# A change to a kernel

A Trainium2 kernel in raw Bass. Each change is traced through the code before it is run; then its result is given, and at the end why.

## The inputs

From the reference program:

~~~python
kernel_name = 'mk_adj_resnorm_d2_adj_r2_c0c3eb'
_drawn_inputs = setup_inputs
def setup_inputs(seed: int=0):
    np.random.seed(seed)
    _w = jnp.asarray
    def _rec_inputs():
        import jax
        import jax.numpy as jnp
        _gk = jax.random.key(seed)
        x = -8.776e-05 + 1 * jax.random.normal(jax.random.fold_in(_gk, 1), (4096, 128), jnp.float32)
        _a = jax.random.bernoulli(jax.random.fold_in(_gk, 2), 0.000976562, (4096, 4096))
        _a = jnp.logical_or(_a, jnp.eye(4096, dtype=bool))
        _af = _a.astype(jnp.float32)
        _af = _af * jax.random.uniform(jax.random.fold_in(_gk, 3), (4096, 4096), jnp.float32, 0.05, 1)
        adj = _af
        return (x, adj)
    x, adj = _rec_inputs()
    def _L0_gnn_setup():
        import jax, jax.numpy as jnp
        import numpy as np
        N = 10000
        D = 128
        F = 128
        K = F // 8
        key = jax.random.key(seed)
        k1, k2, k3, k4, k5 = jax.random.split(key, 5)
        h = jax.random.normal(k1, (N, D), dtype=jnp.float32)
        adj = jax.random.uniform(k2, (N, N), dtype=jnp.float32)
        W1 = jax.random.normal(k3, (D, K), dtype=jnp.float32) * 0.05
        W2 = jax.random.normal(k4, (K, D, F), dtype=jnp.float32) * 0.05
        b = jax.random.normal(k5, (K, F), dtype=jnp.float32) * 0.05
        return {'h': h, 'adj': adj, 'W1': W1, 'W2': W2, 'b': b}
    _L0_gnn_all = _L0_gnn_setup()
    _L0_gnn_in = {k: v for k, v in _L0_gnn_all.items() if k in ('W1', 'W2', 'b')}
    del _L0_gnn_all
    def _L1_gnn_setup():
        import jax, jax.numpy as jnp
        import numpy as np
        N = 4096
        D = 128
        CUTOFF = 1.0
        MU = 1.0
        SIGMA = 0.5
        def sensitivity(r, mu, sigma):
            return jnp.exp(-(1.0 / r - 1.0 / mu) ** 2 / (2.0 * sigma * sigma))
        key = jax.random.key(seed)
        k_z, k_d, k_w = jax.random.split(key, 3)
        z = jax.random.normal(k_z, (N, D), dtype=jnp.float32)
        dist_matrix = jax.random.uniform(k_d, (N, N), dtype=jnp.float32) * 2.0 + 0.05
        W = jax.random.normal(k_w, (D, D), dtype=jnp.float32)
        B = jnp.zeros((D,), dtype=jnp.float32)
        return {'z': z, 'dist_matrix': dist_matrix, 'W': W, 'B': B}
    _L1_gnn_all = _L1_gnn_setup()
    _L1_gnn_in = {k: v for k, v in _L1_gnn_all.items() if k in ('W', 'B')}
    del _L1_gnn_all
    return {'x': x, 'adj': adj, 'L0_gnn_W1': _L0_gnn_in['W1'], 'L0_gnn_W2': _L0_gnn_in['W2'], 'L0_gnn_b': _L0_gnn_in['b'], 'L1_gnn_W': _L1_gnn_in['W'], 'L1_gnn_B': _L1_gnn_in['B']}
def setup_inputs(seed=0):
    import zlib
    import numpy as np
    out = dict(_drawn_inputs(seed))
    spreads = {'L1_gnn_B': (0.0, 0.592)}
    factors = {}
    for name, (base, spread) in spreads.items():
        noise = np.random.default_rng([zlib.crc32(name.encode()), seed]).standard_normal(out[name].shape)
        drawn = base * np.exp(spread * noise) if base else spread * noise
        out[name] = jnp.asarray(drawn.astype(out[name].dtype))
    for name, factor in factors.items():
        out[name] = (out[name] * factor).astype(out[name].dtype)
    return out
~~~

## The kernel

This version passes the check below.

~~~python
from contextlib import ExitStack
import concourse.bass as bass
from concourse import mybir
F32 = mybir.dt.float32
F32R = mybir.dt.float32r
ALU = mybir.AluOpType
ACT = mybir.ActivationFunctionType
P = 128
CH = 4
BW = CH * P
EPS = 1e-5
TINY = 2.0 ** -60
ROW_RING = 4
WT_RING = 8
LATE_SLOTS = 2
L1_BANKS = 4
HW_BANKS = (4, 2)
COL_LAG = 12
SPLIT = (1, 3, 5, 7)
SPLIT_FIRST = (3, 5, 7)
SPLIT_LEAD = 2
DVE_SQUARED = (1, 3, 5, 6, 7)
FIRST_EVEN = 6
LAST_EVEN = 58
LAST_STEPS = (66, 67, 69, 70, 72, 73)
def at_least(engine, semaphore, count):
    if count > 0:
        engine.wait_ge(semaphore, count)
def block_of(tensor, index):
    return tensor[:, bass.ds(index * BW, BW)]
def flat(tile):
    return tile.rearrange("p c n -> p (c n)")
def gnn_kernel(nc, adjT, xT, W1, W1T, W2, b0, W, B, outT):
    NB = adjT.shape[0]
    K = W1.shape[1]
    D = xT.shape[0]
    N = NB * BW
    KG = CH
    QUARTERS = K // KG
    HALF = CH // 2
    GROUPS = HALF * QUARTERS
    STEPS = HALF * K
    FOLDS = HALF * (K.bit_length() - 1)
    TILES = NB * NB
    assert D == P and xT.shape[1] == N and HALF == 2 and NB == WT_RING
    def exp_step(m):
        if m < FIRST_EVEN:
            return 2 * m
        return m + COL_LAG - 5 if m < LAST_EVEN else LAST_STEPS[m - LAST_EVEN]
    def is_split(i):
        return i % NB in (SPLIT if i >= NB else SPLIT_FIRST)
    def on_dve(m):
        if m < FIRST_EVEN or m >= LAST_EVEN:
            return m >= LAST_EVEN
        return m % NB in DVE_SQUARED
    split_tiles = [i for i in range(TILES) if is_split(i)]
    dve_tiles = [m for m in range(TILES) if on_dve(m)]
    act_tiles = [m for m in range(TILES) if not on_dve(m)]
    STEP_COUNT = TILES + COL_LAG + 1
    masks_at = {}
    exps_at = {}
    for m in range(TILES):
        masks_at.setdefault(exp_step(m) - 1, []).append(m)
        exps_at.setdefault(exp_step(m), []).append(m)
    with ExitStack() as ctx:
        def sb(name, shape, dt=F32, stack=ctx):
            return stack.enter_context(nc.sbuf_tensor(name, shape, dt))
        def psum(name, shape, stack=ctx):
            return stack.enter_context(nc.psum_tensor(name, shape, F32))
        def sem(name):
            return ctx.enter_context(nc.semaphore(name))
        x0 = sb("x0", [P, NB * CH, P])
        if SPLIT:
            x0_hi = sb("x0_hi", [P, len(SPLIT) * CH, P], F32R)
            x0_lo = sb("x0_lo", [P, len(SPLIT) * CH, P], F32R)
        sumT = sb("sumT", [P, N])
        row_in = [sb(f"row_in_{s}", [P, CH, BW]) for s in range(ROW_RING)]
        wt = [sb(f"wt_{s}", [P, CH, BW]) for s in range(WT_RING - LATE_SLOTS)]
        x_row = sb("x_row", [P, 2, BW])
        W_sb = sb("W_sb", [P, P])
        W1_sb = sb("W1_sb", [P, K])
        W1T_sb = sb("W1T_sb", [K, P])
        b0_sb = sb("b0_sb", [K, P])
        W1b = sb("W1b", [P, P])
        B_sb = sb("B_sb", [P, CH, P])
        mean_w = sb("mean_w", [P, P])
        centre_w = sb("centre_w", [P, P])
        with ExitStack() as first:
            W2_in = sb("W2_in", [P, K, P], F32, first)
            W2_hi = sb("W2_hi", [P, K, P], F32R, first)
            W2_lo = sb("W2_lo", [P, K, P], F32R, first)
            x_in = sb("x_in", [P, 2, BW], F32, first)
            x_hi = sb("x_hi", [P, 2, BW], F32R, first)
            x_lo = sb("x_lo", [P, 2, BW], F32R, first)
            prods = sb("prods", [P, HALF, K, P], F32, first)
            node = sb("node", [P, 2, CH, K], F32, first)
            part_acc = sb("part_acc", [P, HALF, P], F32, first)
        if SPLIT:
            adj_hi = [sb(f"adj_hi_{s}", [P, CH, BW], F32R) for s in range(2)]
            adj_lo = [sb(f"adj_lo_{s}", [P, CH, BW], F32R) for s in range(2)]
        wt += [sb(f"wt_{s}", [P, CH, BW]) for s in range(WT_RING - LATE_SLOTS, WT_RING)]
        y = sb("y", [P, BW])
        sq = sb("sq", [P, 2, BW])
        rstd = sb("rstd", [P, 2, BW])
        x1T = y
        msg = sb("msg", [P, 2, CH, P])
        acc_ps = psum("acc_ps", [P, 2, BW])
        node_ps = [acc_ps[:, s, 0:CH * K] for s in range(2)]
        with ExitStack() as first:
            hw_ps = [psum(f"hw_ps_{half}", [P, banks, KG, P], first) for half, banks in enumerate(HW_BANKS)]
        l1_ps = psum("l1_ps", [P, L1_BANKS, BW])
        yc_ps = psum("yc_ps", [P, BW])
        var_ps = psum("var_ps", [P, BW])
        w1b_ps = var_ps[:, 0:P]
        msg_ps = var_ps.rearrange("p (c f) -> p c f", f=P)
        yc2_ps = [acc_ps[:, j % 2, :] if j < NB - 2 else l1_ps[:, j % 2, :] for j in range(NB)]
        var2_ps = [yc_ps, var_ps]
        const_in = sem("const_in")
        w1_in = sem("w1_in")
        w2_in = [sem(f"w2_in_{q}") for q in range(QUARTERS)]
        x_in_sem = [sem(f"x_in_{s}") for s in range(2)]
        x_row_in = [sem(f"x_row_in_{s}") for s in range(2)]
        row_tile_in = [sem(f"row_tile_in_{s}") for s in range(ROW_RING)]
        wt_in = [sem(f"wt_in_{s}") for s in range(WT_RING)]
        mean_w_filled = sem("mean_w_filled")
        centre_w_filled = sem("centre_w_filled")
        w1b_made = sem("w1b_made")
        w1b_copied = sem("w1b_copied")
        w2_hi_made = sem("w2_hi_made")
        w2_lo_made = sem("w2_lo_made")
        x_hi_made = sem("x_hi_made")
        x_lo_made = sem("x_lo_made")
        node_made = sem("node_made")
        node_copied = sem("node_copied")
        hw_made = [sem(f"hw_made_{h}") for h in range(2)]
        prods_made = sem("prods_made")
        fold_step = sem("fold_step")
        sum_step = sem("sum_step")
        x0_hi_made = sem("x0_hi_made")
        x0_lo_made = sem("x0_lo_made")
        adj_hi_made = sem("adj_hi_made")
        adj_lo_made = sem("adj_lo_made")
        row_tile_done = sem("row_tile_done")
        acc_done = sem("acc_done")
        y_made = sem("y_made")
        yc_made = sem("yc_made")
        sq_made = sem("sq_made")
        var_made = sem("var_made")
        ln_var_made = sem("ln_var_made")
        rstd_made = sem("rstd_made")
        x1_made = sem("x1_made")
        x1_added = sem("x1_added")
        msg_made = sem("msg_made")
        msg_copied = sem("msg_copied")
        mask_made = sem("mask_made")
        ln_made = sem("ln_made")
        inv_made = sem("inv_made")
        dve_square_made = sem("dve_square_made")
        act_square_made = sem("act_square_made")
        wts_made = sem("wts_made")
        col_tile_done = sem("col_tile_done")
        sum_added = sem("sum_added")
        yc2_made = sem("yc2_made")
        sq2_made = sem("sq2_made")
        var2_made = sem("var2_made")
        ln_var2_made = sem("ln_var2_made")
        rstd2_made = sem("rstd2_made")
        out_made = sem("out_made")
        out_stored = sem("out_stored")
        CONSTS = 4 * 16
        block = ctx.enter_context(nc.Block())
        def load_W2(queue, q):
            ks = slice(q * KG, (q + 1) * KG)
            queue.dma_start(W2_in[:, ks, :], W2[:, ks, :]).then_inc(w2_in[q], 16)
        @block.sync
        def _(sp):
            def load_row_tile(i):
                before = i - ROW_RING
                if before >= 0 and is_split(before):
                    sp.wait_ge(adj_lo_made, split_tiles.index(before) + 1)
                elif before >= 0:
                    sp.wait_ge(row_tile_done, before + 1)
                sp.dma_start(row_in[i % ROW_RING][:, :, :], adjT[i // NB, i % NB]).then_inc(row_tile_in[i % ROW_RING], 16)
            def load_wt(t):
                at_least(sp, col_tile_done, t - WT_RING + 1)
                sp.dma_start(wt[t % WT_RING][:, :, :], adjT[t % NB, t // NB]).then_inc(wt_in[t % WT_RING], 16)
            def load_x_row(r):
                at_least(sp, y_made, r - 1)
                sp.dma_start(x_row[:, r % 2, :], block_of(xT, r)).then_inc(x_row_in[r % 2], 16)
            def load_x(g):
                at_least(sp, x_lo_made, g - 1)
                at_least(sp, node_made, g - 1)
                sp.dma_start(x_in[:, g % 2, :], block_of(xT, g)).then_inc(x_in_sem[g % 2], 16)
            load_x(0)
            for q in range(1, QUARTERS):
                load_W2(sp, q)
            load_x(1)
            sp.dma_start(W1T_sb[:, :], W1T).then_inc(const_in, 16)
            sp.dma_start(b0_sb[:, :], b0).then_inc(const_in, 16)
            sp.dma_start(W_sb[:, :], W).then_inc(const_in, 16)
            sp.dma_start(B_sb[:, :, :], B).then_inc(const_in, 16)
            load_x_row(0)
            for g in (2, 3):
                load_x(g)
            for i in range(ROW_RING):
                load_row_tile(i)
            for t in range(WT_RING - LATE_SLOTS):
                load_wt(t)
            for g in range(4, NB):
                load_x(g)
            sp.wait_ge(sum_step, NB * STEPS)
            sp.wait_ge(fold_step, NB * FOLDS)
            for t in range(WT_RING - LATE_SLOTS, WT_RING):
                load_wt(t)
            for i in range(TILES + COL_LAG):
                if i % NB == 1 and i // NB + 1 < NB:
                    load_x_row(i // NB + 1)
                if i + ROW_RING < TILES:
                    load_row_tile(i + ROW_RING)
                t = i - COL_LAG
                if t >= 0 and t + WT_RING < TILES:
                    load_wt(t + WT_RING)
            for j in range(NB):
                sp.wait_ge(out_made, j + 1)
                sp.dma_start(block_of(outT, j), block_of(sumT, j)).then_inc(out_stored, 16)
            sp.wait_ge(out_stored, 16 * NB)
        @block.tensor
        def _(pe):
            def node_product(g):
                s = g % 2
                pe.wait_ge(x_in_sem[s], 16 * (g // 2 + 1))
                at_least(pe, node_copied, g - 1)
                for c in range(CH):
                    mm = pe.matmul(node_ps[s][:, c * K:(c + 1) * K], x_in[:, s, c * P:(c + 1) * P], W1_sb[:, :],
                                   start=True, stop=True)
                mm.then_inc(node_made, 1)
            def hidden(g):
                s = g % 2
                pe.wait_ge(x_lo_made, g + 1)
                for n in range(GROUPS):
                    for half in range(2):
                        banks = HW_BANKS[half]
                        if half == 0:
                            c, q = n % 2, n // 2
                            at_least(pe, sum_step, g * STEPS + (n - banks) // 2 * 2 * KG + 2 * KG)
                        else:
                            c, q = HALF + n // QUARTERS, n % QUARTERS
                            at_least(pe, prods_made, g * GROUPS + n + 1 - banks)
                        if g == 0:
                            pe.wait_ge(w2_lo_made, q + 1)
                        out = hw_ps[half][:, n % banks, :, :]
                        nodes = slice(c * P, (c + 1) * P)
                        ks = slice(q * KG, (q + 1) * KG)
                        pe.matmul(out, x_hi[:, s, nodes], W2_hi[:, ks, :], start=True, stop=False)
                        pe.matmul(out, x_hi[:, s, nodes], W2_lo[:, ks, :], start=False, stop=False)
                        pe.matmul(out, x_lo[:, s, nodes], W2_hi[:, ks, :], start=False,
                                  stop=True).then_inc(hw_made[half], 1)
                    if n == GROUPS // 2 - 1 and g + 1 < NB:
                        node_product(g + 1)
            def row_tile(i):
                r, g = i // NB, i % NB
                acc = acc_ps[:, r % 2, :]
                if g == 0:
                    at_least(pe, y_made, r - 1)
                if is_split(i):
                    n = split_tiles.index(i)
                    pe.wait_ge(x0_lo_made, SPLIT.index(g) + 1)
                    pe.wait_ge(adj_lo_made, n + 1)
                    hi, lo = adj_hi[n % 2], adj_lo[n % 2]
                    for c in range(CH):
                        k = SPLIT.index(g) * CH + c
                        pe.matmul(acc, x0_hi[:, k, :], hi[:, c, :], start=(g == 0 and c == 0), stop=False)
                        pe.matmul(acc, x0_hi[:, k, :], lo[:, c, :], start=False, stop=False)
                        mm = pe.matmul(acc, x0_lo[:, k, :], hi[:, c, :], start=False, stop=False)
                else:
                    if r == 0:
                        pe.wait_ge(sum_step, (g + 1) * STEPS)
                        pe.wait_ge(fold_step, (g + 1) * FOLDS)
                    pe.wait_ge(row_tile_in[i % ROW_RING], 16 * (i // ROW_RING + 1))
                    for c in range(CH):
                        mm = pe.matmul(acc, x0[:, g * CH + c, :], row_in[i % ROW_RING][:, c, :],
                                       start=(g == 0 and c == 0), stop=False)
                mm.then_inc(row_tile_done, 1)
            def node_bias(r):
                pe.wait_ge(x_row_in[r % 2], 16 * (r // 2 + 1))
                if r == 0:
                    pe.wait_ge(w1b_copied, 1)
                pe.matmul(acc_ps[:, r % 2, :], W1b[:, :], x_row[:, r % 2, :], start=False, stop=True).then_inc(acc_done, 1)
            def centre(r):
                pe.wait_ge(y_made, r + 1)
                if r == 0:
                    pe.wait_ge(centre_w_filled, 2)
                pe.matmul(yc_ps[:, :], centre_w[:, :], y[:, :], start=True, stop=True).then_inc(yc_made, 1)
            def variance(r):
                pe.wait_ge(sq_made, r + 1)
                at_least(pe, msg_copied, r)
                pe.matmul(var_ps[:, :], mean_w[:, :], sq[:, 0, :], start=True, stop=True).then_inc(var_made, 1)
            def messages(r):
                pe.wait_ge(x1_made, r + 1)
                pe.wait_ge(ln_var_made, r + 1)
                for c in range(CH):
                    mm = pe.matmul(msg_ps[:, c, :], x1T[:, c * P:(c + 1) * P], W_sb[:, :], start=True, stop=True)
                mm.then_inc(msg_made, 1)
            def col_tile(t):
                c, j = t // NB, t % NB
                if j == 0:
                    pe.wait_ge(msg_copied, c + 1)
                at_least(pe, sum_added, t - L1_BANKS + 1)
                pe.wait_ge(wts_made, t + 1)
                for k in range(CH):
                    mm = pe.matmul(l1_ps[:, t % L1_BANKS, :], msg[:, c % 2, k, :], wt[t % WT_RING][:, k, :],
                                   start=(k == 0), stop=(k == CH - 1))
                mm.then_inc(col_tile_done, 1)
            def centre2(j):
                pe.wait_ge(sum_added, TILES - NB + j + 1)
                if j < NB - 2:
                    at_least(pe, out_made, j - 1)
                pe.matmul(yc2_ps[j], centre_w[:, :], block_of(sumT, j), start=True,
                          stop=True).then_inc(yc2_made, 1)
            def variance2(j):
                pe.wait_ge(sq2_made, j + 1)
                at_least(pe, ln_var2_made, j - 1)
                pe.matmul(var2_ps[j % 2][:, :], mean_w[:, :], sq[:, j % 2, :], start=True,
                          stop=True).then_inc(var2_made, 1)
            pe.wait_ge(w1_in, 16)
            node_product(0)
            for g in range(NB):
                hidden(g)
            pe.wait_ge(const_in, CONSTS)
            pe.wait_ge(sum_step, NB * STEPS)
            pe.wait_ge(prods_made, NB * GROUPS)
            pe.matmul(w1b_ps, W1T_sb[:, :], b0_sb[:, :], start=True, stop=True).then_inc(w1b_made, 1)
            pe.wait_ge(mean_w_filled, 1)
            for i in range(STEP_COUNT + 2):
                r, g = i // NB, i % NB
                if i < TILES:
                    row_tile(i)
                    if g == NB - 1:
                        node_bias(r)
                if g == 0 and 1 <= r <= NB:
                    centre(r - 1)
                if g == 3 and 1 <= r <= NB:
                    messages(r - 1)
                t = i - COL_LAG
                if 0 <= t < TILES:
                    col_tile(t)
                if g == 1 and 1 <= r <= NB:
                    variance(r - 1)
                j = t - (TILES - NB)
                if 0 <= j - 1 < NB:
                    centre2(j - 1)
                if 0 <= j - 2 < NB:
                    variance2(j - 2)
        @block.scalar
        def _(act):
            def copy_node(g):
                s = g % 2
                act.wait_ge(node_made, g + 1)
                at_least(act, sum_step, (g - 1) * STEPS)
                at_least(act, prods_made, (g - 1) * GROUPS)
                act.activation(node[:, s, :, :], node_ps[s].rearrange("p (c k) -> p c k", k=K),
                               ACT.Copy).then_inc(node_copied, 1)
            def round_x(g):
                s = g % 2
                act.wait_ge(x_in_sem[s], 16 * (g // 2 + 1))
                for half in range(2):
                    at_least(act, hw_made[half], (g - 1) * GROUPS)
                act.activation(x_hi[:, s, :], x_in[:, s, :], ACT.Copy).then_inc(x_hi_made, 1)
            def round_x0(g):
                n = SPLIT.index(g)
                act.wait_ge(sum_step, (g + 1) * STEPS)
                act.wait_ge(fold_step, (g + 1) * FOLDS)
                act.activation(x0_hi[:, n * CH:(n + 1) * CH, :], x0[:, g * CH:(g + 1) * CH, :],
                               ACT.Copy).then_inc(x0_hi_made, 1)
            def first_stage(g):
                s = g % 2
                act.wait_ge(node_copied, g + 1)
                for n in range(GROUPS):
                    c2, q = n // QUARTERS, n % QUARTERS
                    act.wait_ge(hw_made[1], g * GROUPS + n + 1)
                    if q == 0:
                        at_least(act, fold_step, (g - 1) * FOLDS + (c2 + 1) * FOLDS // HALF)
                    for kk in range(KG):
                        k = q * KG + kk
                        op = act.activation(prods[:, c2, k, :], hw_ps[1][:, n % HW_BANKS[1], kk, :], ACT.Copy,
                                            scale=node[:, s, HALF + c2, k:k + 1])
                    op.then_inc(prods_made, 1)
                    if n == 0 and g + 1 < NB:
                        round_x(g + 1)
                    if n == GROUPS - 3 and g + 1 < NB:
                        copy_node(g + 1)
                    if n == GROUPS - 2 and g - 1 in SPLIT:
                        round_x0(g - 1)
            def take_ln(t):
                w = wt[t % WT_RING]
                act.wait_ge(mask_made, t + 1)
                act.activation(w[:, :, :], w[:, :, :], ACT.Ln, bias=TINY).then_inc(ln_made, 1)
            def take_inverse(t):
                w = wt[t % WT_RING]
                act.wait_ge(ln_made, t + 1)
                act.activation(w[:, :, :], w[:, :, :], ACT.Exp, scale=-1.0).then_inc(inv_made, 1)
            def take_square(t):
                w = wt[t % WT_RING]
                act.wait_ge(inv_made, t + 1)
                act.activation(w[:, :, :], w[:, :, :], ACT.Square, bias=-1.0).then_inc(act_square_made, 1)
            def take_exp(t):
                w = wt[t % WT_RING]
                if on_dve(t):
                    act.wait_ge(dve_square_made, dve_tiles.index(t) + 1)
                    act.activation(w[:, :, :], w[:, :, :], ACT.Exp, bias=-2.0, scale=-2.0).then_inc(wts_made, 1)
                else:
                    act.wait_ge(act_square_made, act_tiles.index(t) + 1)
                    act.activation(w[:, :, :], w[:, :, :], ACT.Exp, scale=-2.0).then_inc(wts_made, 1)
            def square(r):
                act.wait_ge(yc_made, r + 1)
                at_least(act, var_made, r)
                act.activation(sq[:, 0, :], yc_ps[:, :], ACT.Square).then_inc(sq_made, 1)
            def inverse_root(r):
                act.wait_ge(var_made, r + 1)
                at_least(act, x1_made, r)
                act.activation(rstd[:, 0, :], var_ps[:, :], ACT.Ln, bias=EPS).then_inc(ln_var_made, 1)
                act.wait_ge(ln_var_made, r + 1)
                act.activation(rstd[:, 0, :], rstd[:, 0, :], ACT.Exp, scale=-0.5).then_inc(rstd_made, 1)
            def square2(j):
                act.wait_ge(yc2_made, j + 1)
                at_least(act, var2_made, j - 1)
                act.activation(sq[:, j % 2, :], yc2_ps[j], ACT.Square).then_inc(sq2_made, 1)
            def inverse_root2(j):
                act.wait_ge(var2_made, j + 1)
                at_least(act, out_made, j - 1)
                act.activation(rstd[:, j % 2, :], var2_ps[j % 2][:, :], ACT.Ln, bias=EPS).then_inc(ln_var2_made, 1)
                act.wait_ge(ln_var2_made, j + 1)
                act.activation(rstd[:, j % 2, :], rstd[:, j % 2, :], ACT.Exp, scale=-0.5).then_inc(rstd2_made, 1)
            load_W2(act, 0)
            act.dma_start(W1_sb[:, :], W1).then_inc(w1_in, 16)
            act.preload_act_table_set("natural_log_exp_and_others")
            round_x(0)
            copy_node(0)
            for g in range(NB):
                first_stage(g)
            left = []
            for i in range(STEP_COUNT + 2):
                r, g = i // NB, i % NB
                if g == 1 and 1 <= r <= NB:
                    square(r - 1)
                if g == 2 and 1 <= r <= NB:
                    inverse_root(r - 1)
                for t in exps_at.get(i, []):
                    take_ln(t)
                    take_inverse(t)
                if i == 0 and NB - 1 in SPLIT:
                    round_x0(NB - 1)
                for t in left:
                    take_exp(t)
                left = []
                for t in exps_at.get(i, []):
                    if on_dve(t):
                        left.append(t)
                    else:
                        take_square(t)
                        take_exp(t)
                j = i - COL_LAG - (TILES - NB)
                if 0 <= j - 1 < NB:
                    square2(j - 1)
                if 0 <= j - 2 < NB:
                    inverse_root2(j - 2)
        @block.vector
        def _(dve):
            def first_remainder_of_x():
                dve.wait_ge(x_hi_made, 1)
                dve.tensor_tensor(x_lo[:, 0, :], x_in[:, 0, :], x_hi[:, 0, :], ALU.subtract).then_inc(x_lo_made, 1)
            def sum_over_k(g):
                s = g % 2
                dve.wait_ge(node_copied, g + 1)
                for q in range(QUARTERS):
                    dve.wait_ge(hw_made[0], g * GROUPS + 2 * q + 2)
                    for kk in range(KG):
                        for c in range(HALF):
                            k = q * KG + kk
                            acc = part_acc[:, c, :]
                            hw = hw_ps[0][:, (2 * q + c) % HW_BANKS[0], kk, :]
                            scale = node[:, s, c, k:k + 1]
                            at_least(dve, sum_step, g * STEPS + 2 * k + c - 1)
                            if k == 0:
                                dve.tensor_scalar(acc, hw, scale, None, ALU.mult).then_inc(sum_step, 1)
                            else:
                                out = x0[:, g * CH + c, :] if k == K - 1 else acc
                                dve.scalar_tensor_tensor(out=out, in0=hw, scalar=scale, in1=acc, op0=ALU.mult,
                                                         op1=ALU.add).then_inc(sum_step, 1)
            def remainder_of_x0(g):
                n = SPLIT.index(g)
                mine = slice(n * CH, (n + 1) * CH)
                whole = slice(g * CH, (g + 1) * CH)
                dve.wait_ge(x0_hi_made, n + 1)
                dve.tensor_tensor(x0_lo[:, mine, :], x0[:, whole, :], x0_hi[:, mine, :],
                                  ALU.subtract).then_inc(x0_lo_made, 1)
            def split_row_tile(i):
                n = split_tiles.index(i)
                hi, lo = adj_hi[n % 2], adj_lo[n % 2]
                whole = row_in[i % ROW_RING]
                dve.wait_ge(row_tile_in[i % ROW_RING], 16 * (i // ROW_RING + 1))
                if n >= 2:
                    dve.wait_ge(row_tile_done, split_tiles[n - 2] + 1)
                dve.tensor_copy(flat(hi[:, :, :]), flat(whole[:, :, :])).then_inc(adj_hi_made, 1)
                dve.wait_ge(adj_hi_made, n + 1)
                dve.tensor_tensor(flat(lo[:, :, :]), flat(whole[:, :, :]), flat(hi[:, :, :]),
                                  ALU.subtract).then_inc(adj_lo_made, 1)
            def mask(t):
                w = flat(wt[t % WT_RING][:, :, :])
                dve.wait_ge(wt_in[t % WT_RING], 16 * (t // WT_RING + 1))
                dve.scalar_tensor_tensor(out=w, in0=w, scalar=1.0, in1=w, op0=ALU.is_lt,
                                         op1=ALU.mult).then_inc(mask_made, 1)
            def take_square(t):
                w = flat(wt[t % WT_RING][:, :, :])
                dve.wait_ge(inv_made, t + 1)
                dve.scalar_tensor_tensor(out=w, in0=w, scalar=2.0, in1=w, op0=ALU.subtract,
                                         op1=ALU.mult).then_inc(dve_square_made, 1)
            def residual(r):
                dve.wait_ge(acc_done, r + 1)
                at_least(dve, msg_made, r)
                at_least(dve, x1_added, r)
                dve.scalar_tensor_tensor(out=y[:, :], in0=acc_ps[:, r % 2, :], scalar=0.0, in1=x_row[:, r % 2, :],
                                         op0=ALU.max, op1=ALU.add).then_inc(y_made, 1)
            def scale_row(r):
                dve.wait_ge(rstd_made, r + 1)
                dve.wait_ge(yc_made, r + 1)
                dve.tensor_tensor(x1T[:, :], yc_ps[:, :], rstd[:, 0, :], ALU.mult).then_inc(x1_made, 1)
            def add_row(r):
                dve.wait_ge(x1_made, r + 1)
                if r == 0:
                    dve.tensor_copy(block_of(sumT, r), x1T[:, :]).then_inc(x1_added, 1)
                    return
                dve.wait_ge(sum_added, last_part(r) + 1)
                dve.tensor_tensor(block_of(sumT, r), block_of(sumT, r), x1T[:, :], ALU.add).then_inc(x1_added, 1)
            def last_part(r):
                return max(t for t in range(r, TILES, NB) if t + COL_LAG + 1 <= NB * (r + 1) + 2)
            def copy_messages(r):
                dve.wait_ge(msg_made, r + 1)
                at_least(dve, col_tile_done, (r - 1) * NB)
                dve.tensor_tensor(msg[:, r % 2, :, :], msg_ps[:, :, :], B_sb[:, :, :], ALU.add).then_inc(msg_copied, 1)
            def add_part(t):
                j = t % NB
                dve.wait_ge(col_tile_done, t + 1)
                if t == j and j > 0:
                    dve.tensor_copy(block_of(sumT, j), l1_ps[:, t % L1_BANKS, :]).then_inc(sum_added, 1)
                    return
                at_least(dve, sum_added, t - NB + 1)
                if NB * (j + 1) + 2 < t + COL_LAG + 1:
                    dve.wait_ge(x1_added, j + 1)
                dve.tensor_tensor(block_of(sumT, j), l1_ps[:, t % L1_BANKS, :], block_of(sumT, j),
                                  ALU.add).then_inc(sum_added, 1)
            def split_W2(q):
                ks = slice(q * KG, (q + 1) * KG)
                dve.wait_ge(w2_in[q], 16)
                dve.tensor_copy(W2_hi[:, ks, :], W2_in[:, ks, :]).then_inc(w2_hi_made, 1)
                dve.wait_ge(w2_hi_made, q + 1)
                dve.tensor_tensor(W2_lo[:, ks, :], W2_in[:, ks, :], W2_hi[:, ks, :],
                                  ALU.subtract).then_inc(w2_lo_made, 1)
            def finish(j):
                dve.wait_ge(rstd2_made, j + 1)
                dve.tensor_tensor(block_of(sumT, j), yc2_ps[j], rstd[:, j % 2, :],
                                  ALU.mult).then_inc(out_made, 1)
            split_W2(0)
            first_remainder_of_x()
            for q in range(1, QUARTERS):
                split_W2(q)
            for g in range(NB):
                sum_over_k(g)
            for half in range(2):
                dve.wait_ge(hw_made[half], NB * GROUPS)
            mask(0)
            dve.wait_ge(w1b_made, 1)
            dve.tensor_copy(W1b[:, :], w1b_ps).then_inc(w1b_copied, 1)
            remainders = [g for g in SPLIT]
            for i in range(STEP_COUNT + 4):
                r, g = i // NB, i % NB
                if g == 0 and 1 <= r <= NB:
                    residual(r - 1)
                if g == 4 and 1 <= r <= NB:
                    copy_messages(r - 1)
                if 0 <= i - COL_LAG - 1 < TILES:
                    add_part(i - COL_LAG - 1)
                if i + SPLIT_LEAD < TILES and is_split(i + SPLIT_LEAD):
                    while remainders and remainders[0] <= (i + SPLIT_LEAD if i + SPLIT_LEAD < NB else NB):
                        remainder_of_x0(remainders.pop(0))
                    split_row_tile(i + SPLIT_LEAD)
                for t in masks_at.get(i, []):
                    mask(t)
                if g == 2 and 1 <= r <= NB:
                    scale_row(r - 1)
                    add_row(r - 1)
                for t in exps_at.get(i - 1, []):
                    if on_dve(t):
                        take_square(t)
                j = i - COL_LAG - (TILES - NB) - 3
                if 0 <= j < NB:
                    finish(j)
        @block.gpsimd
        def _(pool):
            def fold(g):
                step = g * FOLDS
                for c2 in range(HALF):
                    pool.wait_ge(prods_made, g * GROUPS + (c2 + 1) * QUARTERS)
                    left = K // 2
                    while left:
                        out = x0[:, bass.ds(g * CH + HALF + c2, 1), :] if left == 1 else prods[:, c2, 0:left, :]
                        if left < K // 2:
                            pool.wait_ge(fold_step, step)
                        pool.tensor_tensor(out, prods[:, c2, 0:left, :], prods[:, c2, left:2 * left, :],
                                           ALU.add).then_inc(fold_step, 1)
                        step = step + 1
                        left //= 2
            def remainder_of_x(g):
                s = g % 2
                pool.wait_ge(x_hi_made, g + 1)
                pool.tensor_tensor(x_lo[:, s, :], x_in[:, s, :], x_hi[:, s, :], ALU.subtract).then_inc(x_lo_made, 1)
            pool.memset(mean_w[:, :], 1.0 / D).then_inc(mean_w_filled, 1)
            pool.memset(centre_w[:, :], -1.0 / D).then_inc(centre_w_filled, 1)
            pool.wait_ge(centre_w_filled, 1)
            pool.affine_select(out=centre_w[:, :], in_=centre_w[:, :], pattern=[[-1, P]], compare_op=ALU.not_equal,
                               fill=1.0 - 1.0 / D, base=0, channel_multiplier=1).then_inc(centre_w_filled, 1)
            for g in range(NB):
                if g + 1 < NB:
                    remainder_of_x(g + 1)
                fold(g)
def kernel(x, adj, L0_gnn_W1, L0_gnn_W2, L0_gnn_b, L1_gnn_W, L1_gnn_B):
    import numpy as np
    import concourse.bacc as bacc
    from concourse.bass_utils import run_bass_kernel_spmd
    x, adj, W1, W2, b0, W, B = (np.asarray(a) for a in (x, adj, L0_gnn_W1, L0_gnn_W2, L0_gnn_b, L1_gnn_W, L1_gnn_B))
    n, d = x.shape
    blocks = n // BW
    adjT = adj.reshape(blocks, BW, blocks, CH, P).transpose(0, 2, 4, 3, 1)
    arrays = {
        "adjT": adjT, "xT": x.T, "W1": W1, "W1T": W1.T, "W2": W2.transpose(1, 0, 2), "b0": b0, "W": W,
        "B": np.broadcast_to(B, (P, CH, d)),
    }
    arrays = {f"{name}_dram": np.ascontiguousarray(a) for name, a in arrays.items()}
    nc = bacc.Bacc("TRN2", target_bir_lowering=False, num_devices=1)
    args = [nc.dram_tensor(name, a.shape, mybir.dt.from_np(a.dtype), kind="ExternalInput").ap()
            for name, a in arrays.items()]
    outT = nc.dram_tensor("outT_dram", (d, n), F32, kind="ExternalOutput").ap()
    gnn_kernel(nc, *args, outT)
    result = run_bass_kernel_spmd(nc, [arrays], core_ids=[0])
    return np.ascontiguousarray(result.results[0]["outT_dram"].T)
~~~

## The check

Each version is built for the chip and then run in the instruction-level simulator with its race detector on. The run must end, and the outputs must be finite and agree with the reference within bounds. A version can fail by a data race, a semaphore race, a deadlock, NaN or inf, wrong values, a read of memory that it has not written, or a refusal by the build. The simulator fills memory that was never written with NaN and refuses most reads of bytes that still belong to an earlier tile.

## Change 1, to the kernel above

~~~diff
--- before.py
+++ after.py
@@ -15,14 +15,15 @@
 LATE_SLOTS = 2
 L1_BANKS = 4
 HW_BANKS = (4, 2)
-COL_LAG = 12
+COL_LAG = 13
 SPLIT = (1, 3, 5, 7)
 SPLIT_FIRST = (3, 5, 7)
 SPLIT_LEAD = 2
 DVE_SQUARED = (1, 3, 5, 6, 7)
-FIRST_EVEN = 6
-LAST_EVEN = 58
-LAST_STEPS = (66, 67, 69, 70, 72, 73)
+FIRST_STEPS = (0, 3, 5, 7, 10, 12)
+FIRST_EVEN = len(FIRST_STEPS)
+LAST_STEPS = (67, 68, 69, 71, 72, 73)
+LAST_EVEN = 64 - len(LAST_STEPS)
 def at_least(engine, semaphore, count):
     if count > 0:
         engine.wait_ge(semaphore, count)
@@ -45,7 +46,7 @@
     assert D == P and xT.shape[1] == N and HALF == 2 and NB == WT_RING
     def exp_step(m):
         if m < FIRST_EVEN:
-            return 2 * m
+            return FIRST_STEPS[m]
         return m + COL_LAG - 5 if m < LAST_EVEN else LAST_STEPS[m - LAST_EVEN]
     def is_split(i):
         return i % NB in (SPLIT if i >= NB else SPLIT_FIRST)
@@ -111,10 +112,10 @@
         l1_ps = psum("l1_ps", [P, L1_BANKS, BW])
         yc_ps = psum("yc_ps", [P, BW])
         var_ps = psum("var_ps", [P, BW])
-        w1b_ps = var_ps[:, 0:P]
+        w1b_ps = acc_ps[:, 1, P:2 * P]
         msg_ps = var_ps.rearrange("p (c f) -> p c f", f=P)
-        yc2_ps = [acc_ps[:, j % 2, :] if j < NB - 2 else l1_ps[:, j % 2, :] for j in range(NB)]
-        var2_ps = [yc_ps, var_ps]
+        yc2_ps = [(acc_ps[:, 0, :], acc_ps[:, 1, :], yc_ps[:, :])[j % 3] if j < NB - 2 else l1_ps[:, j % 2, :]
+                  for j in range(NB)]
         const_in = sem("const_in")
         w1_in = sem("w1_in")
         w2_in = [sem(f"w2_in_{q}") for q in range(QUARTERS)]
@@ -208,15 +209,16 @@
                 load_wt(t)
             for g in range(4, NB):
                 load_x(g)
-            sp.wait_ge(sum_step, NB * STEPS)
-            sp.wait_ge(fold_step, NB * FOLDS)
-            for t in range(WT_RING - LATE_SLOTS, WT_RING):
-                load_wt(t)
             for i in range(TILES + COL_LAG):
                 if i % NB == 1 and i // NB + 1 < NB:
                     load_x_row(i // NB + 1)
                 if i + ROW_RING < TILES:
                     load_row_tile(i + ROW_RING)
+                if i == 3:
+                    sp.wait_ge(sum_step, NB * STEPS)
+                    sp.wait_ge(fold_step, NB * FOLDS)
+                if 3 <= i < 3 + LATE_SLOTS:
+                    load_wt(WT_RING - LATE_SLOTS + i - 3)
                 t = i - COL_LAG
                 if t >= 0 and t + WT_RING < TILES:
                     load_wt(t + WT_RING)
@@ -230,6 +232,8 @@
                 s = g % 2
                 pe.wait_ge(x_in_sem[s], 16 * (g // 2 + 1))
                 at_least(pe, node_copied, g - 1)
+                if g == 3:
+                    pe.wait_ge(w1b_copied, 1)
                 for c in range(CH):
                     mm = pe.matmul(node_ps[s][:, c * K:(c + 1) * K], x_in[:, s, c * P:(c + 1) * P], W1_sb[:, :],
                                    start=True, stop=True)
@@ -257,6 +261,9 @@
                                   stop=True).then_inc(hw_made[half], 1)
                     if n == GROUPS // 2 - 1 and g + 1 < NB:
                         node_product(g + 1)
+                    if n == GROUPS // 2 and g == 1:
+                        pe.wait_ge(const_in, CONSTS)
+                        pe.matmul(w1b_ps, W1T_sb[:, :], b0_sb[:, :], start=True, stop=True).then_inc(w1b_made, 1)
             def row_tile(i):
                 r, g = i // NB, i % NB
                 acc = acc_ps[:, r % 2, :]
@@ -283,8 +290,6 @@
                 mm.then_inc(row_tile_done, 1)
             def node_bias(r):
                 pe.wait_ge(x_row_in[r % 2], 16 * (r // 2 + 1))
-                if r == 0:
-                    pe.wait_ge(w1b_copied, 1)
                 pe.matmul(acc_ps[:, r % 2, :], W1b[:, :], x_row[:, r % 2, :], start=False, stop=True).then_inc(acc_done, 1)
             def centre(r):
                 pe.wait_ge(y_made, r + 1)
@@ -314,22 +319,18 @@
             def centre2(j):
                 pe.wait_ge(sum_added, TILES - NB + j + 1)
                 if j < NB - 2:
-                    at_least(pe, out_made, j - 1)
+                    at_least(pe, out_made, j - 2)
                 pe.matmul(yc2_ps[j], centre_w[:, :], block_of(sumT, j), start=True,
                           stop=True).then_inc(yc2_made, 1)
             def variance2(j):
                 pe.wait_ge(sq2_made, j + 1)
-                at_least(pe, ln_var2_made, j - 1)
-                pe.matmul(var2_ps[j % 2][:, :], mean_w[:, :], sq[:, j % 2, :], start=True,
+                at_least(pe, ln_var2_made, j)
+                pe.matmul(var_ps[:, :], mean_w[:, :], sq[:, j % 2, :], start=True,
                           stop=True).then_inc(var2_made, 1)
             pe.wait_ge(w1_in, 16)
             node_product(0)
             for g in range(NB):
                 hidden(g)
-            pe.wait_ge(const_in, CONSTS)
-            pe.wait_ge(sum_step, NB * STEPS)
-            pe.wait_ge(prods_made, NB * GROUPS)
-            pe.matmul(w1b_ps, W1T_sb[:, :], b0_sb[:, :], start=True, stop=True).then_inc(w1b_made, 1)
             pe.wait_ge(mean_w_filled, 1)
             for i in range(STEP_COUNT + 2):
                 r, g = i // NB, i % NB
@@ -339,7 +340,7 @@
                         node_bias(r)
                 if g == 0 and 1 <= r <= NB:
                     centre(r - 1)
-                if g == 3 and 1 <= r <= NB:
+                if g == 4 and 1 <= r <= NB:
                     messages(r - 1)
                 t = i - COL_LAG
                 if 0 <= t < TILES:
@@ -428,7 +429,7 @@
             def inverse_root2(j):
                 act.wait_ge(var2_made, j + 1)
                 at_least(act, out_made, j - 1)
-                act.activation(rstd[:, j % 2, :], var2_ps[j % 2][:, :], ACT.Ln, bias=EPS).then_inc(ln_var2_made, 1)
+                act.activation(rstd[:, j % 2, :], var_ps[:, :], ACT.Ln, bias=EPS).then_inc(ln_var2_made, 1)
                 act.wait_ge(ln_var2_made, j + 1)
                 act.activation(rstd[:, j % 2, :], rstd[:, j % 2, :], ACT.Exp, scale=-0.5).then_inc(rstd2_made, 1)
             load_W2(act, 0)
@@ -533,7 +534,7 @@
                 dve.wait_ge(sum_added, last_part(r) + 1)
                 dve.tensor_tensor(block_of(sumT, r), block_of(sumT, r), x1T[:, :], ALU.add).then_inc(x1_added, 1)
             def last_part(r):
-                return max(t for t in range(r, TILES, NB) if t + COL_LAG + 1 <= NB * (r + 1) + 2)
+                return max(t for t in range(r, TILES, NB) if t + COL_LAG + 1 <= NB * (r + 1) + 3)
             def copy_messages(r):
                 dve.wait_ge(msg_made, r + 1)
                 at_least(dve, col_tile_done, (r - 1) * NB)
@@ -545,7 +546,7 @@
                     dve.tensor_copy(block_of(sumT, j), l1_ps[:, t % L1_BANKS, :]).then_inc(sum_added, 1)
                     return
                 at_least(dve, sum_added, t - NB + 1)
-                if NB * (j + 1) + 2 < t + COL_LAG + 1:
+                if NB * (j + 1) + 3 < t + COL_LAG + 1:
                     dve.wait_ge(x1_added, j + 1)
                 dve.tensor_tensor(block_of(sumT, j), l1_ps[:, t % L1_BANKS, :], block_of(sumT, j),
                                   ALU.add).then_inc(sum_added, 1)
@@ -566,32 +567,34 @@
                 split_W2(q)
             for g in range(NB):
                 sum_over_k(g)
+                if g == 1:
+                    dve.wait_ge(w1b_made, 1)
+                    dve.tensor_copy(W1b[:, :], w1b_ps).then_inc(w1b_copied, 1)
             for half in range(2):
                 dve.wait_ge(hw_made[half], NB * GROUPS)
             mask(0)
-            dve.wait_ge(w1b_made, 1)
-            dve.tensor_copy(W1b[:, :], w1b_ps).then_inc(w1b_copied, 1)
             remainders = [g for g in SPLIT]
             for i in range(STEP_COUNT + 4):
                 r, g = i // NB, i % NB
                 if g == 0 and 1 <= r <= NB:
                     residual(r - 1)
-                if g == 4 and 1 <= r <= NB:
+                if g == 5 and 1 <= r <= NB:
                     copy_messages(r - 1)
+                if g == 3 and 1 <= r <= NB:
+                    scale_row(r - 1)
                 if 0 <= i - COL_LAG - 1 < TILES:
                     add_part(i - COL_LAG - 1)
+                if g == 3 and 1 <= r <= NB:
+                    add_row(r - 1)
+                for t in exps_at.get(i - 1, []):
+                    if on_dve(t):
+                        take_square(t)
+                for t in masks_at.get(i, []):
+                    mask(t)
                 if i + SPLIT_LEAD < TILES and is_split(i + SPLIT_LEAD):
                     while remainders and remainders[0] <= (i + SPLIT_LEAD if i + SPLIT_LEAD < NB else NB):
                         remainder_of_x0(remainders.pop(0))
                     split_row_tile(i + SPLIT_LEAD)
-                for t in masks_at.get(i, []):
-                    mask(t)
-                if g == 2 and 1 <= r <= NB:
-                    scale_row(r - 1)
-                    add_row(r - 1)
-                for t in exps_at.get(i - 1, []):
-                    if on_dve(t):
-                        take_square(t)
                 j = i - COL_LAG - (TILES - NB) - 3
                 if 0 <= j < NB:
                     finish(j)
~~~

### Trace

1. Hunks, with NB=8, K=16, QUARTERS=4, GROUPS=8, STEPS=32, FOLDS=8, TILES=64, STEP_COUNT=78.
- Constants: COL_LAG 13; exp steps 0,3,5,7,10,12, then m+8 for m=6..57, then 67,68,69,71,72,73.
- `w1b_ps` moves to `acc_ps[:, 1, P:2 * P]`; `yc2_ps` rotates over acc 0, acc 1, yc_ps; `var2_ps` is removed.
- SP: loads of wt 6 and 7 move to i=3,4, after the `sum_step`/`fold_step` waits.
- PE: `node_product(3)` waits `w1b_copied`; the W1b matmul moves into `hidden(1)`, n=4; `node_bias` loses its wait; `centre2`, `variance2` waits change; the pre-loop waits on `const_in`, `sum_step`, `prods_made` go; `messages` moves to g=4.
- ACT: `inverse_root2` reads `var_ps`.
- DVE: offsets +3; W1b copy after `sum_over_k(1)`; loop reordered.

2. W1b bank. PSUM layout: acc_ps banks 0-1; hw_ps 2-5 and 6-7, reused by l1_ps 2-5, yc_ps 6, var_ps 7. `w1b_ps` shares bank 1 with `node_ps[1]` (columns 0:64). The Trainium skill, page "PSUM — Partial Sum Buffer", states that two engines in one bank and quadrant collide even at disjoint columns. Does ACT `copy_node(1)` overlap the W1b matmul? `hidden(1)` half 1 at n=4 has `at_least(pe, prods_made, g * GROUPS + n + 1 - banks)` = 11; `copy_node(1)` sits at n=5 of `first_stage(0)`, and `first_stage(1)` begins with `act.wait_ge(node_copied, g + 1)`. So it is complete. DVE's copy waits `w1b_made`. The next writer, `node_product(3)`, waits `w1b_copied`; `copy_node(3)` follows it. Bank 1 is ordered throughout.

3. Deadlock from `const_in`? SP issues the four constants after `load_x(1)`, whose waits are zero. DVE's `sum_over_k(1)` needs the half-0 groups of `hidden(1)` up to n=7, which come after the matmul; the copy precedes `sum_over_k(2)`; `node_product(3)` at `hidden(2)` n=3 needs that copy. `hidden(2)` n=0..3 need `sum_step` ≤ 64. No cycle. `node_bias(0)` and `messages` inherit `w1b_copied` and `const_in` from PE's earlier waits; `copy_messages` inherits `const_in` for B_sb through `msg_made`.

4. Removed `sum_step`/`prods_made` waits before the PE loop. l1_ps, yc_ps and var_ps alias hw_ps. First write to yc_ps is `centre(0)` at step 8, after `row_tile(6)` waited `sum_step` 224 only; but `row_tile(7)` is split and waits `x0_lo_made` 4, which follows `round_x0(7)` with `sum_step` 256 and `fold_step` 64; `fold(7)` waits `prods_made` 64. All hw_ps readers finish before step 8. `row_tile(0)` writes bank 0, last read by `copy_node(6)`: `hidden(7)` waits `prods_made` up to 63, beyond `first_stage(6)`'s wait on `node_copied` 7. Bank 1 at `row_tile(8)` follows `prods_made` 64. These aliases hold.

5. SP late loads. At i=3, `load_row_tile(7)` waits `adj_lo_made` 1 (tile 3), made at DVE step 1. DVE step 1 first has no masks (mask(1) is at step 2). Then wt 6, 7 load after the same two waits as before. adj_hi/lo and wt 6-7 alias first-stage buffers; DVE writes adj_hi at step 1 after `remainder_of_x0(3)`. DVE itself waited `hw_made` 64. Layout in bytes per partition: W2_in 0-8K, W2_hi 8-16K, W2_lo 16-24K, x_in 24-28K, x_hi, x_lo to 36K, prods 36-52K. adj_hi and adj_lo take 0-32K, covering x_in and x_hi, whose readers precede `hw_made` 64; wt 6-7 take 32-48K, guarded by `fold_step`. mask(6) is at step 13, far later.

6. ACT/DVE cycle check. ACT step 0: ln(0), inverse(0), `round_x0(7)`, square(0), exp(0). `round_x0(1,3,5)` are in `first_stage`. ACT step s needs mask at DVE step s-1; DVE `take_square` at s+1 needs ACT inverse at s; ACT exp of left tiles at s+1. `col_tile(t)` at PE step t+13 needs `wts_made` t+1: exp at t+8 or t+9; t=5 at 12; t=63 at 74 against 76; t=61 at 72 against 74. `wts_made` order: left tiles run before same-step tiles, one tile per step, steps strictly increasing (57→65, 58→67), so the counts are in order. mask(t) at step t+7 needs `load_wt(t)`, needing `col_tile(t-8)` at PE step t+5, which needs `add_part(t-12)` at DVE step t+2. SP issues it at its i=t+5, after `load_row_tile(t+9)`, needing tile t+5 done or, where that tile is split, only its split. Tile 58: mask at 66, col_tile(50) at 63; tile 63: mask 72, col_tile(55) at 68. Dependencies point backwards.

7. Row chain, r-1 at base b=8r. DVE residual b, PE centre b, ACT square b+1, PE variance b+1 (waits `msg_copied` r-1, DVE step b-3), ACT root b+2, DVE scale b+3, PE messages b+4, DVE copy b+5, PE `col_tile` with j=0, t=8(r-1), at step b+5. Within DVE b+5 the copy comes first. PE step b+4 `row_tile` is not split; PE b+5 `row_tile` needs the split at DVE b+3's end, after mask(b-4) needing PE step b+1. `scale_row` overwrites y after `centre` read it, through `yc_made`. `centre(r)` rewriting yc_ps follows `y_made`, which waits `msg_made` and `x1_added`. This chain is sound.

8. sumT. `add_part(t)` at step t+14; `add_row(r)` at 8r+11, after add_part in the same step. `last_part(r)`: t ≤ 8r-3, t≡r mod 8. r=1: t=1, done at step 15 ≤ 19. r=5: t=37 exactly, step 51, same step and earlier in order. r=7: t=47. The complementary wait `NB * (j + 1) + 3 < t + COL_LAG + 1` covers later parts; t=0: 11<14, waits `x1_added` 1. Writers are chained both ways.

9. Tail. `centre2(j)` at PE step 70+j, `variance2(j)` 71+j; ACT `square2` 70+j, `inverse_root2` 71+j; DVE `finish` 72+j; `add_part(56+j)` at 70+j. acc banks: `residual(6)`, `(7)` precede, as `add_part(56)` waits `x1_added` 1 only, but `col_tile(56)` waits `msg_copied` 8, which follows `y_made` 8. yc_ps for j=2 was read by `scale_row(7)`, also before `msg_made` 8. Reuse by j+3 waits `out_made` j-2, that is finish(j-3), which follows square2. j=6: l1 bank 0 was read by `add_part(60)`, j=7: bank 1 by `add_part(61)`; waits `sum_added` 63, 64 cover them. `col_tile(63)` uses bank 3.

10. Single var_ps. `variance2(0)` follows `col_tile(56)`'s `msg_copied` 8. `at_least(pe, ln_var2_made, j)` covers the Ln read of j-1, issued at ACT step 70+j after `square2(j)`. `centre2(j)` precedes in PE order, so no cycle. sq slot: `var2_made` j-1 covers j-2; sq slot 0 for j=0 follows variance(7). rstd slot: `out_made` j-1; rstd 0 at j=0 follows `scale_row(7)`. yc2 bank: ACT square2 completes before DVE finish through `rstd2_made`. Loop ranges reach step 78 on PE/ACT and 79 on DVE, inside 80 and 82.

11. Accumulation bits: the W1b `start=True` in bank 1 falls between closed groups; `row_tile(8)` restarts the bank.

12. No fault was found. The riskiest new access is the W1b matmul into bank 1, closed by the `prods_made` 11 wait and `pe.wait_ge(w1b_copied, 1)`. The forecast is a pass.

Verdict before the run: it passes the check (chance of passing: 80 in 100).

### Result

The version passed the check. It also gave the right result on a Trainium2 chip.

## Why change 1 passed

A near version failed with a data race:

~~~text
PsumBankConflict: PSUM bank conflict (core 0): PE WRITE(acc_ps) and the earlier DVE READ(acc_ps) both use PSUM bank 1, partitions 0-31, and nothing orders them: the earlier instruction is DVE instruction #74 and engine PE is only synchronized with DVE instructions through #73.
Prior Instruction I-3216 : DVE TensorCopy wait:S[w1b_made]>=1 out=[dt.float32@W1b_set:[[128, 128], [1, 128]]] in=[dt.float32@acc_ps_set+640:[[1024, 128], [1, 128]]]  update:S[w1b_copied]++1
[cut]
~~~

From that version to this one:

~~~diff
--- before.py
+++ after.py
@@ -233,4 +233,6 @@
                 pe.wait_ge(x_in_sem[s], 16 * (g // 2 + 1))
                 at_least(pe, node_copied, g - 1)
+                if g == 3:
+                    pe.wait_ge(w1b_copied, 1)
                 for c in range(CH):
                     mm = pe.matmul(node_ps[s][:, c * K:(c + 1) * K], x_in[:, s, c * P:(c + 1) * P], W1_sb[:, :],
@@ -289,6 +291,4 @@
             def node_bias(r):
                 pe.wait_ge(x_row_in[r % 2], 16 * (r // 2 + 1))
-                if r == 0:
-                    pe.wait_ge(w1b_copied, 1)
                 pe.matmul(acc_ps[:, r % 2, :], W1b[:, :], x_row[:, r % 2, :], start=False, stop=True).then_inc(acc_done, 1)
             def centre(r):
~~~

The tightest place is `w1b_ps = acc_ps[:, 1, P:2 * P]`, which shares a PSUM bank with `node_ps[1]` (columns 0:64). The deciding rule comes from the Trainium skill, page "PSUM — Partial Sum Buffer": two engines must be kept apart per bank and quadrant, even at disjoint columns. The message applies the same rule.

DVE reads the bank in `dve.tensor_copy(W1b[:, :], w1b_ps)` after `sum_over_k(1)`. PE's next write there is `node_product(3)`, at n=3 of `hidden(2)`. The line `if g == 3: pe.wait_ge(w1b_copied, 1)` orders the two.

The near version waited for `w1b_copied` only in `node_bias(0)`, long after. Its message names the copy, I-3216, at offset 640 (512 + 128). It does not print the PE write, which is likely `node_product(3)`; the counts fit. DVE issues 8 instructions in `split_W2`, 1 remainder and 64 sum steps, 73 in all, so the copy is #74. At n=3 `hidden(2)` has waited for `sum_step` 64 at most, which is #73.

In the original kernel `w1b_ps` lay in `var_ps` and was copied after the whole first stage, so `node_product` never met it. Dropping the `node_bias` wait is safe because PE has already waited in `node_product(3)`.

The trace in hindsight. Step 2 decided it: it found the shared bank and closed it with `pe.wait_ge(w1b_copied, 1)`, the line the near version lacked in `node_product`. Its `prods_made` 11 recounts as 8+4+1-2.

Step 4 is false in "`hidden(7)` waits `prods_made` up to 63": the value is 56+7+1-2 = 62. The conclusion stands, since `first_stage(6)` ends at 56. Step 9 mixes its indices in "Reuse by j+3 waits `out_made` j-2": `centre2(j)` waits `out_made` j-2, so `centre2(j+3)` waits `out_made` j+1, that is `finish(j)`. Its conclusion stands too.

Steps 2, 4 and 5 assumed allocation in declaration order with freed space reused, which is not printed. The message confirms only that slot 1 of `acc_ps` is bank 1. The run with the race detector raised nothing on the other aliases.

To carry over. When a PSUM result is moved into unused columns of a bank that another engine still uses, find the previous reader and the next writer of that bank, not of those columns. Check that the wait on the evacuating copy sits before that next matmul, not only before the consumer of the copied data.
